# A change to a kernel

A Trainium2 kernel in raw Bass. Each change is traced through the code before it is run; then its result is given, and at the end why.

## The inputs

The reference program's inputs, by name, type and shape:

~~~text
x: float32 [128, 128, 64]
adj: float32 [128, 128, 128]
nodemask: float32 [128, 128]
L0_gnn_W1: float32 [128, 192]
L0_gnn_b1: float32 [192]
L0_gnn_W2: float32 [192, 64]
L0_gnn_b2: float32 [64]
L1_gnn_W0: float32 [64, 128]
L1_gnn_b0: float32 [128]
L1_gnn_W1: float32 [128, 128]
L1_gnn_b1: float32 [128]
L1_gnn_W2: float32 [128, 128]
L1_gnn_b2: float32 [128]
L1_gnn_Wout: float32 [128, 64]
L1_gnn_bout: float32 [64]
L2_gnn_weight: float32 [64, 64]
L2_gnn_bias: float32 [64]
L2_gnn_gamma: float32 [64]
L2_gnn_beta: float32 [64]
L3_gnn_t: float32 []
L3_gnn_W1: float32 [128, 64]
L3_gnn_b1: float32 [64]
L3_gnn_W2: float32 [64, 64]
L3_gnn_b2: float32 [64]
L3_gnn_E1: float32 [128, 64]
L3_gnn_be1: float32 [64]
L3_gnn_E2: float32 [64, 1]
L3_gnn_be2: float32 [1]
~~~

## The kernel

This version passes the check below. Parts that the changes do not touch are left out, as marked.

~~~python
import concourse.bass as bass
from concourse import mybir
from contextlib import ExitStack
F32 = mybir.dt.float32
F16 = mybir.dt.float16
I32 = mybir.dt.int32
ALU = mybir.AluOpType
ACT = mybir.ActivationFunctionType
AX = mybir.AxisListType
def gnn_stack_kernel(nc, a, out):
    B, N, F = a["x"].shape
    H = a["L0_gnn_W2"].shape[0]
    D1 = a["L1_gnn_W0"].shape[1]
    GS = 4
    NG = B // GS
    NI = NG // 2
    SU = 4
    SC = 2 * SU
    SS = 3
    SB = 2
    SW = 256
    MAXR = -(-N // SC)
    MINC = 2
    NC = MAXR - MINC
    MAXC = MAXR
    DIV, SH = 21846, 16
    EPS = 1e-5
    KEY = 257.0
    XC = 512
    NXC = B * F // XC
    GX = XC // F
    ctx = ExitStack()
    with ctx:
        def sb(name, shape, dt=F32):
            return ctx.enter_context(nc.sbuf_tensor(name, shape, dt))
        def sem(name):
            return ctx.enter_context(nc.semaphore(name))
# ... lines 38 to 90 left out
        CH = SC * N
# ... lines 92 to 95 left out
        def place(size):
            places[0] += size
            assert places[0] <= 2 * (B * F + 4 * XC)
            return work[:, places[0] - size:places[0]]
# ... lines 100 to 144 left out
        slots = ctx.enter_context(nc.psum_tensor("slot_banks", [N, 4 * 512], F32))
        bank = [slots[:, n * 512:(n + 1) * 512] for n in range(4)]
        bank += [ctx.enter_context(nc.psum_tensor(f"bank{n}", [N, 512], F32)) for n in range(4, 8)]
# ... lines 148 to 170 left out
        def row(ap, n):
            return ap.rearrange("(a n) -> a n", a=1)
        def spread(ap, n):
            return ap.unsqueeze(0).broadcast_to([N, n])
# ... lines 175 to 192 left out
        ALL_W = 16 * len(loads)
        def load_adj(eng, g, p):
            eng.dma_start(adj_in[:, p, :].rearrange("i (b j) -> i b j", j=N), adj_v[:, ds(GS * g, GS), :])\
               .then_inc(s_adj[p], 16)
        def layernorm_std(act, n):
            act.wait_ge(s_var64, n)
            nc.scalar.activation(std[:, :], var[:, :], ACT.Sqrt, bias=eps_col[:, 0:1], scale=1.0 / F)\
              .then_inc(s_std, 1)
# ... lines 201 to 216 left out
        def stats(b):
            return nc.vector.bn_stats(bn6[:, ds(b, 1), :].rearrange("p a t -> p (a t)"), x[:, ds(b * F, F)])
        with nc.Block() as block:
            @block.sync
            def _(sp):
                load_adj(sp, 0, 0)
                for n in range(4):
                    sp.dma_start(x3[:, 32 * n:32 * n + 32, :], x_v[:, 32 * n:32 * n + 32, :]).then_inc(s_x[n], 16)
                load_adj(sp, 1, 1)
                for dst, src in loads:
                    sp.dma_start(dst, src).then_inc(s_w, 16)
# ... lines 228 to 257 left out
            def _(act):
                for dst, src in loads0:
                    act.dma_start(dst, src).then_inc(s_w0, 16)
                act.wait_ge(s_const, 1)
                layernorm_std(act, 1)
            @block.tensor
            def _(pe):
                pe.wait_ge(s_const, 1)
                pe.wait_ge(s_w0, ALL_W0)
                nc.tensor.transpose(bank[0][:, 0:N], nm_in[:, :], ident[:, :]).then_inc(s_nmT, 1)
                pe.wait_ge(s_nm, 1)
                nc.tensor.matmul(bank[1][:, 0:B], ones[:, :], nm[:, :], start=True, stop=True).then_inc(s_cnt, 1)
# ... lines 270 to 273 left out
                def settled(ins):
                    steps[0] += 1
                    ins.then_inc(s_vstep, 1)
                    dve.wait_ge(s_vstep, steps[0])
# ... lines 278 to 280 left out
                def x_stats(n):
                    dve.wait_ge(s_x[n], 16)
                    for b in range(n * B // 4, (n + 1) * B // 4):
                        last = stats(b)
                    last.then_inc(s_bn, 1)
# ... lines 286 to 322 left out
        s_rows = sem("rows_per_candidate_made")
        s_sum = sem("rows_per_candidate_summed")
        s_nop = sem("slot_count_step")
        s_n = sem("slot_counts_ready")
        s_st = sem("first_host_rows_made")
        s_first = sem("first_host_rows_copied")
        s_host = sem("host_rows_ready")
# ... lines 330 to 350 left out
        s_hmT = sem("sum_transpose_copied")
        s_W2 = sem("layer0_update_made")
        s_x0 = sem("x_updated_layer0")
        s_bn0 = sem("layer1_stats_made")
        pT, pU, pSmall = bank[6][:, 0:2 * N], bank[7][:, 0:F], bank[7][:, F:F + GS * NC]
        pA3, pDeg, pH, pAC = bank[5], bank[4], bank[4], bank[6]
        def unit(pair, first, count):
            return slots[:, pair * SU * SW:(pair + 1) * SU * SW].rearrange("p (t c) -> p t c", c=SW)[:, first:first + count, 0:H]
        def known(v):
            return isinstance(v, int)
        def pe_adj(pe, g, p, use):
            pe.wait_ge(s_adj[p], use * 16 + 16)
            pe.wait_ge(s_hostT, g)
            pe.wait_ge(s_h, g + 1)
            for q in range(GS):
                last = nc.tensor.transpose(pA3[:, q * N:(q + 1) * N], adj_in[:, p, q * N:(q + 1) * N], ident[:, :])
            last.then_inc(s_adjTp, 1)
            for q in range(GS):
                last = nc.tensor.transpose(pH[0:F, q * N:(q + 1) * N], h0[:, q * F:(q + 1) * F], ident[:, :])
            last.then_inc(s_hTp, 1)
        def pe_rank(pe, g, p):
            pe.wait_ge(s_mask, g + 1)
            pe.wait_ge(s_hT, g + 1)
            nc.tensor.matmul(pA3[:, :], rankw[:, :], mask[:, p, :], start=True, stop=True)
            nc.tensor.matmul(pDeg[F:F + 1, :], ones16[:, 0:1], mask[:, p, :], start=True, stop=True)\
              .then_inc(s_rank, 1)
        def pe_degrees(pe, g, p):
            pe.wait_ge(s_mask, g + 1)
            pe.wait_ge(s_host, g)
            for q in range(GS):
                last = nc.tensor.matmul(pSmall[:, q:q + 1], mask[:, p, q * N:(q + 1) * N], ones16[:, 0:1],
                                        start=True, stop=True)
            last.then_inc(s_dc, 1)
        def pe_sum_rows(pe, g):
            pe.wait_ge(s_rows, g + 1)
            nc.tensor.matmul(pSmall, ones16[:, :], rows_or[:, :, :].rearrange("p q c -> p (q c)"),
                             start=True, stop=True).then_inc(s_sum, 1)
        def pe_first_rows(pe, g):
            pe.wait_ge(s_n, g + 1)
            nc.tensor.matmul(pSmall[:, 0:GS], before16[:, :], pieces[:, :], start=True, stop=True).then_inc(s_st, 1)
        def pe_rank_nodes(pe, g, p):
            pe.wait_ge(s_rs, g + 1)
            for q in range(GS):
                last = nc.tensor.matmul(pA3[:, q * N:(q + 1) * N], mask[:, p, q * N:(q + 1) * N], rankw[:, :],
                                        start=True, stop=True)
            last.then_inc(s_rkT, 1)
        def pe_host_ranks(pe, g, p):
            pe.wait_ge(s_rankT, g + 1)
            pe.wait_ge(s_host, g + 1)
            pe.wait_ge(s_deg, g + 1)
            for q in range(GS):
                cols = slice(q * N, (q + 1) * N)
                nc.tensor.matmul(pA3[:, cols], rankT[:, cols], host[:, p, cols], start=True, stop=False)
                nc.tensor.matmul(pA3[:, cols], ones16[0:1, :], row_slots[:, :], start=False, stop=True)
                last = nc.tensor.matmul(pH[:, cols], host[:, p, cols], ident16[:, :], start=True, stop=True)
            last.then_inc(s_hr, 1)
        def pe_ac(pe, b, g, p, q):
            pe.wait_ge(s_hT, g + 1)
            pe.wait_ge(s_hi, b)
            if not (known(b) and b < 4):
                pe.wait_ge(s_hmT, b - 3)
            nc.tensor.matmul(pAC[:, 0:2 * H], hT0[:, p, q * N:(q + 1) * N], wac[:, :], start=True, stop=True)\
              .then_inc(s_AC, 1)
        def pe_transpose_sum(pe, b, g, p, q):
            pe.wait_ge(s_hm, b + 1)
            pe.wait_ge(s_hostT, g + 1)
            if not (known(b) and b + 4 > B):
                pe.wait_ge(s_hi, b + 4)
            else:
                pe.wait_ge(s_hmT, b)
            part = hostT[:, p, q * N:(q + 1) * N]
            nc.tensor.matmul(pT[:, 0:N], hm[:, q % 2, 0:N], ident[:, :], start=True, stop=False, is_transpose=True)
            nc.tensor.matmul(pT[:, 0:N], hm2[:, q % 2, 0:N], part, start=False, stop=True)
            nc.tensor.matmul(pT[0:H - N, N:2 * N], hm[:, q % 2, N:H], ident[:, :], start=True, stop=False,
                             is_transpose=True)
            nc.tensor.matmul(pT[0:H - N, N:2 * N], hm2[:, q % 2, N:H], part, start=False, stop=True)\
              .then_inc(s_T, 1)
        def pe_update(pe, b, g, p, q):
            pe.wait_ge(s_hmT, b + 1)
            pe.wait_ge(s_deg, g + 1)
            pe.wait_ge(s_x0, b)
            if known(b) and b == 0:
                pe.wait_ge(s_n, 2)
            nc.tensor.matmul(pU, hmTa[:, q % 2, :], w2a[:, :], start=True, stop=False)
            nc.tensor.matmul(pU, hmTb[:, p, q * N:(q + 1) * N], w2b[:, :], start=False, stop=True).then_inc(s_W2, 1)
        def pe_seeds(pair, count, node, q):
            for t in range(0, count, SB):
                n = min(SB, count - t)
                for e, part in enumerate((ac_hi, ac_lo)):
                    nc.tensor.matmul(unit(pair, t, n), node, part[:, q, 0:H].unsqueeze(1).broadcast_to([N, n, H]),
                                     start=(e == 0), stop=False)
        def pe_gathers(pair, count, hot, q):
            for t in range(count):
                for e, part in enumerate((ac_hi, ac_lo)):
                    last = nc.tensor.matmul(unit(pair, t, 1), hot(t), part[:, q, H:2 * H].unsqueeze(1),
                                            start=False, stop=(e == 1 and (t % SB == SB - 1 or t == count - 1)))
            return last
        def pe_half(pe, k, q, at, cnt):
            pair = (q + k) % 2
            pe_seeds(pair, SU, ident16[:, :], q)
            if k == 0:
                pe.wait_ge(s_G, cnt)
            pe_gathers(pair, SU, lambda t: onehot[:, ds(at + (k * SU + t) * N, N)], q).then_inc(s_done[k], 1)
        def pe_slots(pe, b, g, u, q, regs, between):
            cnt, prev, pos = regs
            def next_chunk():
                pe.reg_mov(prev, cnt)
                pe.reg_add(cnt, cnt, 1)
                pe.reg_alu(pos, pos, CH, ALU.bitwise_xor)
                return pe.snap(pos, min_val=0, max_val=CH)
            pe.wait_ge(s_lo, b + 1)
            pe.wait_ge(s_n, g + 1)
            n = pe.value_load(chunks[0:1, ds(b, 1)], min_val=1, max_val=NC + 1)
            at = next_chunk()
            if not (known(b) and b == 0):
                pe.wait_ge(s_free[1], prev)
            pe_half(pe, 0, q, at, cnt)
            if not (known(b) and b == 0):
                pe.wait_ge(s_free2, b)
            pe_half(pe, 1, q, at, cnt)
            with pe.Fori(0, n):
                at = next_chunk()
                pe.wait_ge(s_free[0], prev)
                pe_half(pe, 0, q, at, cnt)
                pe.wait_ge(s_free[1], prev)
                pe_half(pe, 1, q, at, cnt)
            between()
            pe.wait_ge(s_host, g + 1)
            pe.wait_ge(s_free[0], cnt)
            pe_seeds(q % 2, SS, host[:, u, q * N:(q + 1) * N], q)
            pe.wait_ge(s_G2, b + 1)
            pe_gathers(q % 2, SS, lambda t: onehot2[:, t * N:(t + 1) * N], q).then_inc(s_done2, 1)
        def around(i, body, *more):
            for u in range(2):
                g = 2 * i + u
                for q in range(GS):
                    nxt = None if known(g) and g == NG - 1 else g + 1
                    body(8 * i + 4 * u + q, g, u, q, nxt, 1 - u, i if u == 0 else i + 1)
        def all_iterations(eng, body, prefetch_back_edge=False):
            around(0, body)
            with nc.Fori(1, NI - 1, engines=bass.OrderedEngineSet([eng.engine]),
                         hint_back_edge=prefetch_back_edge) as i:
                around(i, body)
            around(NI - 1, body)
        def group_of(b, g, u, q, back):
            r = q - back
            if 0 <= r < GS:
                return g, u, r
            return (g - 1, 1 - u, r + GS) if r < 0 else (g + 1, 1 - u, r - GS)
        def act_adj(act, g, p):
            act.wait_ge(s_adjTp, g + 1)
            nc.scalar.activation(adjT[:, ds(g * (GS * N), GS * N)], pA3[:, :], ACT.Copy)
            nc.scalar.activation(sgn[:, :], pA3[:, :], ACT.Sign).then_inc(s_sg, 1)
            act.wait_ge(s_sg, g + 1)
            nc.scalar.activation(mask[:, p, :], sgn[:, :], ACT.Relu).then_inc(s_mask, 1)
            act.wait_ge(s_hTp, g + 1)
            nc.scalar.activation(hT0[0:F, p, :], pH[0:F, :], ACT.Copy).then_inc(s_hT, 1)
        def act_h(act, g):
            act.wait_ge(s_hTp, g)
            for q in range(GS):
                last = nc.scalar.activation(h0[:, q * F:(q + 1) * F], x[:, ds((g * GS + q) * F, F)], ACT.Relu,
                                            bias=nmr[:, ds(g * GS + q, 1)], scale=rstd[:, ds(g * GS + q, 1)])
            last.then_inc(s_h, 1)
        def act_rank(act, g, p):
            act.wait_ge(s_rank, g + 1)
            for t in range(SC):
                last = nc.scalar.activation(rs[:, p, :, t, :], pA3[:, :].rearrange("p (q j) -> p q j", q=GS),
                                            ACT.Copy, bias=-float(t))
            last.then_inc(s_rs, 1)
        def act_rank_nodes(act, g):
            act.wait_ge(s_rkT, g + 1)
            act.wait_ge(s_first, g + 1)
            for q in range(GS):
                cols = slice(q * N, (q + 1) * N)
                last = nc.scalar.activation(rankT[:, cols], pA3[:, cols], ACT.Identity, bias=shift[:, q:q + 1])
            last.then_inc(s_rankT, 1)
        def act_host_ranks(act, g, p):
            act.wait_ge(s_hr, g + 1)
            nc.scalar.activation(ranks2[:, :], pA3[:, :], ACT.Copy)
            nc.scalar.activation(hostT[:, p, :], pH[:, :], ACT.Copy).then_inc(s_hostT, 1)
            act.wait_ge(s_hostT, g + 1)
            for t in range(SS):
                last = nc.scalar.activation(rs2[:, p, :, t, :], ranks2[:, :].rearrange("p (q j) -> p q j", q=GS),
                                            ACT.Copy, bias=-float(t))
            last.then_inc(s_rs2, 1)
        def act_degrees(act, g, p, updates):
            act.wait_ge(s_rank, g + 1)
            if updates is not None:
                act.wait_ge(s_W2, updates)
            nc.scalar.activation(hmTb[F:F + 1, p, :], pDeg[F:F + 1, :], ACT.Copy).then_inc(s_deg, 1)
        def act_ac(act, b, q):
            act.wait_ge(s_AC, b + 1)
            if not (known(b) and b < 2):
                act.wait_ge(s_lo, b - 1)
                act.wait_ge(s_pads, b - 1)
            nc.scalar.activation(ac32[:, q % 2, :], pAC[:, 0:2 * H], ACT.Copy)
            nc.scalar.activation(ac_hi[:, q, :], pAC[:, 0:2 * H], ACT.Copy).then_inc(s_hi, 1)
        def act_pads(act, b, g, p, q):
            act.wait_ge(s_n, g + 1)
            act.wait_ge(s_hi, b + 1)
            if not (known(b) and b < 4):
                act.wait_ge(s_free2, b - 3)
            nc.scalar.activation(pads[:, q, :], ac32[:, q % 2, 0:H], ACT.Relu,
                                 scale=neg_pad[:, p, q:q + 1]).then_inc(s_pads, 1)
        def act_sum(act, b, p, q):
            act.wait_ge(s_T, b + 1)
            nc.scalar.activation(hmTa[:, q % 2, :], pT[:, 0:N], ACT.Copy, scale=unscale[:, 0:1])
            nc.scalar.activation(hmTb[0:H - N, p, q * N:(q + 1) * N], pT[0:H - N, N:2 * N], ACT.Copy,
                                 scale=unscale[0:H - N, 0:1]).then_inc(s_hmT, 1)
        def dve_rows(dve, g):
            v = nc.vector
            dve.wait_ge(s_dc, g + 1)
            v.tensor_scalar(degp[:, :], pSmall[:, 0:GS], float(SS - 1), None, ALU.add).then_inc(s_nop, 1)
            dve.wait_ge(s_nop, 12 * g + 1)
            v.tensor_tensor(over[:, :, :], degp[:, :].unsqueeze(2).broadcast_to([N, GS, NC]),
                            cand[:, :].unsqueeze(1).broadcast_to([N, GS, NC]), ALU.subtract).then_inc(s_nop, 1)
            dve.wait_ge(s_nop, 12 * g + 2)
            v.tensor_scalar(over_i[:, :, :], over[:, :, :], float(SS - 1), float(DIV), ALU.max, ALU.mult)\
             .then_inc(s_nop, 1)
            dve.wait_ge(s_nop, 12 * g + 3)
            v.tensor_scalar(rows_i[:, :, :], over_i[:, :, :], SH, None, ALU.arith_shift_right).then_inc(s_nop, 1)
            dve.wait_ge(s_nop, 12 * g + 4)
            v.tensor_copy(rows_or[:, :, :], rows_i[:, :, :]).then_inc(s_rows, 1)
        def dve_counts(dve, g, p):
            v = nc.vector
            dve.wait_ge(s_sum, g + 1)
            v.tensor_scalar(over[:, :, :], pSmall.rearrange("p (q c) -> p q c", q=GS), float(N), None, ALU.is_gt)\
             .then_inc(s_nop, 1)
            dve.wait_ge(s_nop, 12 * g + 5)
            v.tensor_reduce(nfull[:, :], over[:, :, :], AX.X, ALU.add).then_inc(s_nop, 1)
            dve.wait_ge(s_nop, 12 * g + 6)
            v.tensor_scalar(chunks[:, ds(g * GS, GS)], nfull[0:1, :], 1.0, None, ALU.add)
            v.tensor_scalar(own[:, :], nfull[:, :], float(SC), float(SC * MINC), ALU.mult, ALU.add).then_inc(s_nop, 1)
            dve.wait_ge(s_nop, 12 * g + 7)
            v.tensor_tensor(left[:, :], degp[:, :], own[:, :], ALU.subtract).then_inc(s_nop, 1)
            dve.wait_ge(s_nop, 12 * g + 8)
            v.tensor_scalar(left_i[:, :], left[:, :], float(SS - 1), float(DIV), ALU.max, ALU.mult).then_inc(s_nop, 1)
            dve.wait_ge(s_nop, 12 * g + 9)
            v.tensor_scalar(pieces_i[:, :], left_i[:, :], SH, None, ALU.arith_shift_right).then_inc(s_nop, 1)
            dve.wait_ge(s_nop, 12 * g + 10)
            v.tensor_copy(pieces[:, :], pieces_i[:, :])
            v.scalar_tensor_tensor(out=pad[:, :], in0=pieces_i[:, :], scalar=-float(SS), in1=left[:, :],
                                   op0=ALU.mult, op1=ALU.add).then_inc(s_nop, 1)
            dve.wait_ge(s_nop, 12 * g + 11)
            v.tensor_scalar(neg_pad[:, p, :], pad[:, :], -float(SS - 1), 1.0 / SU, ALU.add, ALU.mult).then_inc(s_n, 1)
        def dve_first_rows(dve, g, p):
            dve.wait_ge(s_st, g + 1)
            dve.wait_ge(s_host, g)
            nc.vector.tensor_copy(start[:, :], pSmall[:, 0:GS])
            nc.vector.tensor_tensor(end[:, :], pSmall[:, 0:GS], pieces[:, :], ALU.add)
            nc.vector.scalar_tensor_tensor(out=shift[:, :], in0=pSmall[:, 0:GS], scalar=float(SS), in1=own[:, :],
                                           op0=ALU.mult, op1=ALU.subtract).then_inc(s_first, 1)
            dve.wait_ge(s_first, g + 1)
            for q in range(GS):
                nc.vector.tensor_scalar(host[:, p, q * N:(q + 1) * N], row16[:, :], start[:, q:q + 1], None, ALU.is_ge)
            for q in range(GS):
                last = nc.vector.tensor_scalar(past[:, q * N:(q + 1) * N], row16[:, :], end[:, q:q + 1], None, ALU.is_ge)
            last.then_inc(s_nop, 1)
            dve.wait_ge(s_nop, 12 * g + 12)
            nc.vector.tensor_tensor(host[:, p, :], host[:, p, :], past[:, :], ALU.subtract).then_inc(s_host, 1)
        def dve_onehot(dve, ranks, key, pos):
            dve.reg_alu(pos, pos, CH, ALU.bitwise_xor)
            at = dve.snap(pos, min_val=0, max_val=CH)
            nc.vector.tensor_scalar(onehot[:, ds(at, CH)], ranks.rearrange("p t j -> p (t j)"),
                                    slot_key[:, ds(key, 1)], None, ALU.is_equal).then_inc(s_G, 1)
        def dve_shared_onehot(dve, g, u, q):
            dve.wait_ge(s_rs2, g + 1)
            nc.vector.tensor_scalar(onehot2, rs2[:, u, q, :, :].rearrange("p t j -> p (t j)"),
                                    slot_key[:, 0:1], None, ALU.is_equal).then_inc(s_G2, 1)
        def dve_half(k, q, first):
            sums = acc[:, q, :].rearrange("p (t h) -> p t h", t=SU)
            before = pads[:, q, :].unsqueeze(1).broadcast_to([N, SU, H]) if first else sums
            nc.vector.scalar_tensor_tensor(out=sums, in0=unit((q + k) % 2, 0, SU), scalar=0.0, in1=before,
                                           op0=ALU.min, op1=ALU.add).then_inc(s_free[k], 1)
        def dve_slots(dve, b, g, u, q, regs, halfway, after):
            cnt, prev, pos, count_reg = regs
            n = dve.snap(count_reg, min_val=1, max_val=NC + 1)
            dve.reg_add(cnt, cnt, 1)
            dve.wait_ge(s_pads, b + 1)
            dve.wait_ge(s_done[0], cnt)
            dve_half(0, q, True)
            with dve.Fori(0, n) as c:
                dve_onehot(dve, rs[:, u, q, :, :], c + 1, pos)
                dve.reg_mov(prev, cnt)
                dve.reg_add(cnt, cnt, 1)
                dve.wait_ge(s_done[1], prev)
                dve.wait_ge(s_free[0], prev)
                dve_half(1, q, False)
                dve.wait_ge(s_done[0], cnt)
                dve.wait_ge(s_free[1], prev)
                dve_half(0, q, False)
            halfway()
            dve_shared_onehot(dve, g, u, q)
            dve.wait_ge(s_done[1], cnt)
            dve.wait_ge(s_free[0], cnt)
            dve_half(1, q, False)
            if not (known(b) and b == B - 1):
                g1, p1, q1 = group_of(b, g, u, q, -1)
                dve.wait_ge(s_rs, g1 + 1)
                dve_onehot(dve, rs[:, p1, q1, :, :], 0, pos)
                dve.wait_ge(s_n, g1 + 1)
                dve.reg_load(count_reg, chunks[0:1, ds(b + 1, 1)])
            if not (known(b) and b < 2):
                dve.wait_ge(s_hm, b - 1)
            dve.wait_ge(s_done2, b + 1)
            nc.vector.tensor_scalar(acc2[:, q % 2, :].rearrange("p (t h) -> p t h", t=SS), unit(q % 2, 0, SS),
                                    0.0, None, ALU.min).then_inc(s_free2, 1)
            after()
        def dve_update(dve, b):
            xb = x[:, ds(b * F, F)]
            dve.wait_ge(s_x0, b)
            dve.wait_ge(s_W2, b + 1)
            nc.vector.tensor_tensor(xb, pU, xb, ALU.add).then_inc(s_x0, 1)
            if not (known(b) and b == 0):
                stats(b - 1)
        def pool_low(pool, b, q):
            pool.wait_ge(s_hi, b + 1)
            nc.gpsimd.tensor_tensor(ac_lo[:, q, :], ac32[:, q % 2, :], ac_hi[:, q, :], ALU.subtract)\
              .then_inc(s_lo, 1)
        def pool_sum(pool, b, q):
            pool.wait_ge(s_free2, b + 1)
            nc.gpsimd.tensor_tensor(acc[:, q, 0:2 * H], acc[:, q, 0:2 * H], acc[:, q, 2 * H:4 * H], ALU.add)
            shared = acc2[:, q % 2, :]
            nc.gpsimd.tensor_tensor(shared[:, 0:H], shared[:, 0:H], shared[:, H:2 * H], ALU.add).then_inc(s_half, 1)
            pool.wait_ge(s_half, b + 1)
            nc.gpsimd.tensor_tensor(hm[:, q % 2, :], acc[:, q, 0:H], acc[:, q, H:2 * H], ALU.add)
            nc.gpsimd.tensor_tensor(hm2[:, q % 2, :], shared[:, 0:H], shared[:, 2 * H:3 * H], ALU.add).then_inc(s_hm, 1)
        with nc.Block() as block:
            @block.sync
            def _(sp):
                with sp.Fori(1, NI) as i:
                    for p in range(2):
                        sp.wait_ge(s_adjTp, 2 * i + p - 1)
                        load_adj(sp, 2 * i + p, p)
            @block.tensor
            def _(pe):
                regs = [pe.alloc_register(f"pe_{r}") for r in ("own_chunk", "own_chunk_before", "onehot_place")]
                pe.reg_mov(regs[0], 0)
                pe.reg_mov(regs[2], 0)
                pe_adj(pe, 0, 0, 0)
                pe_rank(pe, 0, 0)
                pe_degrees(pe, 0, 0)
                pe_ac(pe, 0, 0, 0, 0)
                pe_sum_rows(pe, 0)
                pe_ac(pe, 1, 0, 0, 1)
                pe_first_rows(pe, 0)
                pe_rank_nodes(pe, 0, 0)
                pe_host_ranks(pe, 0, 0)
                def step(b, g, u, q, nxt, p, use):
                    if nxt is not None:
                        if q == 0:
                            pe_adj(pe, nxt, p, use)
                        if q == 3:
                            pe_rank_nodes(pe, nxt, p)
                    if not (known(b) and b + 2 >= B):
                        pe_ac(pe, b + 2, *group_of(b, g, u, q, -2))
                    def between():
                        if not (known(b) and b < 1):
                            pe_transpose_sum(pe, b - 1, *group_of(b, g, u, q, 1))
                        if not (known(b) and b < 2):
                            pe_update(pe, b - 2, *group_of(b, g, u, q, 2))
                        if nxt is not None:
                            if q == 0:
                                pe_rank(pe, nxt, p)
                                pe_degrees(pe, nxt, p)
                            if q == 1:
                                pe_sum_rows(pe, nxt)
                            if q == 2:
                                pe_first_rows(pe, nxt)
                            if q == 3:
                                pe_host_ranks(pe, nxt, p)
                    pe_slots(pe, b, g, u, q, regs, between)
                all_iterations(pe, step)
                pe_transpose_sum(pe, B - 1, NG - 1, 1, 3)
                pe_update(pe, B - 2, NG - 1, 1, 2)
                pe_update(pe, B - 1, NG - 1, 1, 3)
            @block.scalar
            def _(act):
                act_h(act, 0)
                act_adj(act, 0, 0)
                act_h(act, 1)
                act_rank(act, 0, 0)
                act_degrees(act, 0, 0, None)
                act_ac(act, 0, 0)
                act_ac(act, 1, 1)
                act_pads(act, 0, 0, 0, 0)
                act_rank_nodes(act, 0)
                act_host_ranks(act, 0, 0)
                def step(b, g, u, q, nxt, p, use):
                    if nxt is not None:
                        if q == 0:
                            act_adj(act, nxt, p)
                        if q == 1:
                            act_rank(act, nxt, p)
                        if q == 2:
                            act_degrees(act, nxt, p, None if known(nxt) and nxt < 2 else GS * nxt - GS)
                    if not (known(b) and b + 2 >= B):
                        act_ac(act, b + 2, (q + 2) % GS)
                    if not (known(b) and b + 1 >= B):
                        act_pads(act, b + 1, *group_of(b, g, u, q, -1))
                    if q == 1 and not (known(g) and g + 2 >= NG):
                        act_h(act, g + 2)
                    if nxt is not None and q == 3:
                        act_rank_nodes(act, nxt)
                    if not (known(b) and b < 1):
                        act_sum(act, b - 1, *group_of(b, g, u, q, 1)[1:])
                    if nxt is not None and q == 3:
                        act_host_ranks(act, nxt, p)
                all_iterations(act, step)
                act_sum(act, B - 1, 1, 3)
            @block.vector
            def _(dve):
                regs = [dve.alloc_register(f"dve_{r}")
                        for r in ("own_chunk", "own_chunk_before", "onehot_place", "later_chunks")]
                dve.reg_mov(regs[0], 0)
                dve.reg_mov(regs[2], 0)
                dve_rows(dve, 0)
                dve_counts(dve, 0, 0)
                dve_first_rows(dve, 0, 0)
                dve.wait_ge(s_rs, 1)
                dve_onehot(dve, rs[:, 0, 0, :, :], 0, regs[2])
                dve.wait_ge(s_n, 1)
                dve.reg_load(regs[3], chunks[0:1, 0:1])
                def step(b, g, u, q, nxt, p, use):
                    def halfway():
                        if not (known(b) and b < 3):
                            dve_update(dve, b - 3)
                    def after():
                        if nxt is not None:
                            if q == 0:
                                dve_rows(dve, nxt)
                            if q == 1:
                                dve_counts(dve, nxt, p)
                            if q == 2:
                                dve_first_rows(dve, nxt, p)
                    dve_slots(dve, b, g, u, q, regs, halfway, after)
                all_iterations(dve, step, prefetch_back_edge=True)
                for b in range(B - 3, B):
                    dve_update(dve, b)
                dve.wait_ge(s_x0, B)
                stats(B - 1).then_inc(s_bn0, 1)
            @block.gpsimd
            def _(pool):
                pool_low(pool, 0, 0)
                pool_low(pool, 1, 1)
                def step(b, g, u, q, nxt, p, use):
                    if not (known(b) and b + 2 >= B):
                        pool_low(pool, b + 2, (q + 2) % GS)
                    pool_sum(pool, b, q)
                all_iterations(pool, step)
        s_hn1 = [sem(f"l1_h_normalised{u}") for u in range(2)]
        s_p1 = [sem(f"l1_stage_done{u}") for u in range(2)]
        s_c1 = [sem(f"l1_stage_copied{u}") for u in range(2)]
        s_t1 = [sem(f"l1_update_step{u}") for u in range(2)]
        s_bn1 = sem("layer2_stats_made")
        ST = 7
        s_one = sem("l1_ones_set")
        h1 = work[:, 0:4 * GS * (F + 1)].bitcast(F32).rearrange("p (u q f) -> p u q f", u=2, q=GS)
        aggT = work[0:F + 1, 4 * GS * (F + 1):4 * GS * (F + 1) + 4 * GS * N].bitcast(F32)\
            .rearrange("p (u j) -> p u j", u=2)
        def norm_h1(u, b, q):
            ins = nc.scalar.activation(h1[:, u, q, 0:F], x[:, ds((b + q) * F, F)], ACT.Relu,
                                       bias=nmr[:, ds(b + q, 1)], scale=rstd[:, ds(b + q, 1)])
            if q == GS - 1:
                ins.then_inc(s_hn1[u], 1)
        def l1_bank(u, st):
            return bank[4 * u + (2 if st == ST - 1 else st % 2)]
        def norm_graph(s_done, u, b, q, last):
            ins = nc.scalar.activation(hn[:, u, (q + 1) * F:(q + 2) * F], x[:, ds((b + q) * F, F)], ACT.Relu,
                                       bias=nmr[:, ds(b + q, 1)], scale=rstd[:, ds(b + q, 1)])
            if last:
                ins.then_inc(s_done, 1)
        def grp(u, i):
            return 2 * i + u
        with nc.Block() as block:
            @block.tensor
            def _(pe):
                turn = [pe.alloc_register(f"l1_turn{u}") for u in range(2)]
                for u in range(2):
                    pe.reg_mov(turn[u], 1)
                pe.wait_ge(s_w, ALL_W)
                pe.wait_ge(s_one, 1)
                with pe.Fori(0, NI) as i:
                    for st in range(ST):
                        for u in range(2):
                            ps = l1_bank(u, st)
                            b0 = GS * grp(u, i)
                            pe.wait_ge(s_c1[u], ST * i + st)
                            if st == 0:
                                pe.wait_ge(s_hn1[u], turn[u])
                                pe.reg_add(turn[u], turn[u], 1)
                            if st == 1:
                                last = nc.tensor.matmul(ps[:, :], l1w0[:, :], aggT[:, u, :], start=True, stop=True)
                            for q in range(GS if st != 1 else 0):
                                cols = slice(q * N, (q + 1) * N)
                                if st == 0:
                                    last = nc.tensor.matmul(ps[0:F + 1, cols], h1[:, u, q, :],
                                                            adjT[:, ds((b0 + q) * N, N)], start=True, stop=True)
                                elif st in (3, 5):
                                    last = nc.tensor.matmul(ps[:, cols], msg[:, u, cols],
                                                            adjT[:, ds((b0 + q) * N, N)], start=True, stop=True)
                                elif st in (2, 4):
                                    w = l1w1 if st == 2 else l1w2
                                    last = nc.tensor.matmul(ps[:, cols], hid[:, u, cols], w[:, :], start=True, stop=True)
                                else:
                                    last = nc.tensor.matmul(ps[:, q * F:(q + 1) * F], hid[:, u, cols], l1wo[:, :],
                                                            start=True, stop=True)
                            last.then_inc(s_p1[u], 1)
            @block.scalar
            def _(act):
                layernorm_std(act, 2)
                act.wait_ge(s_ln, 2)
                for u in range(2):
                    for q in range(GS):
                        norm_h1(u, GS * u, q)
                def group_pair(i, more):
                    for st in range(ST):
                        for u in range(2):
                            ps = l1_bank(u, st)
                            if st in (0, 1, 3, 5):
                                act.wait_ge(s_p1[u], ST * i + st + 1)
                            if st == 0:
                                nc.scalar.activation(aggT[:, u, :], ps[0:F + 1, :], ACT.Copy).then_inc(s_c1[u], 1)
                            elif st in (1, 3, 5):
                                nc.scalar.activation(hid[:, u, :], ps[:, :], ACT.Relu).then_inc(s_c1[u], 1)
                            elif more:
                                for q in {2: (0,), 4: (1,), 6: (2, 3)}[st]:
                                    norm_h1(u, GS * grp(u, i + 1), q)
                with act.Fori(0, NI - 1) as i:
                    group_pair(i, True)
                group_pair(NI - 1, False)
            @block.gpsimd
            def _(pool):
                nc.gpsimd.memset(h1[:, :, :, F:F + 1], 1.0).then_inc(s_one, 1)
            @block.vector
            def _(dve):
                dve.wait_ge(s_bn0, 1)
                layernorm_scales(dve, 2)
                dve.wait_ge(s_w, ALL_W)
                def pair_stats(i, first, count):
                    for e in range(first, first + count):
                        last = stats(2 * GS * i + e)
                    return last
                def group_pair(i, before):
                    for st in (2, 4):
                        for u in range(2):
                            dve.wait_ge(s_p1[u], ST * i + st + 1)
                            bias = l1b1 if st == 2 else l1b2
                            nc.vector.tensor_tensor(
                                msg[:, u, :].rearrange("p (q d) -> p q d", q=GS),
                                l1_bank(u, st)[:, :].rearrange("p (q d) -> p q d", q=GS),
                                bias[:, :].unsqueeze(1).broadcast_to([N, GS, D1]), ALU.add).then_inc(s_c1[u], 1)
                        if before is not None:
                            if st == 2:
                                for u in range(2):
                                    dve.wait_ge(s_t1[u], 2 * i)
                            last = pair_stats(before, 0 if st == 2 else GS, GS)
                            if st == 4:
                                last.then_inc(s_bn1, 1)
                    up3 = [upd[:, u, :].rearrange("p (q f) -> p q f", q=GS) for u in range(2)]
                    for u in range(2):
                        dve.wait_ge(s_p1[u], ST * i + ST)
                        nc.vector.tensor_tensor(up3[u], l1_bank(u, ST - 1)[:, 0:GS * F].rearrange("p (q f) -> p q f", q=GS),
                                                l1bo[:, :].unsqueeze(1).broadcast_to([N, GS, F]), ALU.add)\
                          .then_inc(s_c1[u], 1)
                    for u in range(2):
                        dve.wait_ge(s_c1[u], ST * i + ST)
                        nc.vector.tensor_tensor(up3[u], up3[u],
                                                nm[:, ds(GS * grp(u, i), GS)].unsqueeze(2).broadcast_to([N, GS, F]),
                                                ALU.mult).then_inc(s_t1[u], 1)
                    for u in range(2):
                        xg = x[:, ds(GS * grp(u, i) * F, GS * F)]
                        dve.wait_ge(s_t1[u], 2 * i + 1)
                        nc.vector.tensor_tensor(xg, xg, upd[:, u, :], ALU.add).then_inc(s_t1[u], 1)
                group_pair(0, None)
                with dve.Fori(1, NI) as i:
                    group_pair(i, i - 1)
                for u in range(2):
                    dve.wait_ge(s_t1[u], 2 * NI)
                pair_stats(NI - 1, 0, 2 * GS).then_inc(s_bn1, 1)
        s_hn2 = [sem(f"l2_h_normalised{u}") for u in range(2)]
        s_p2 = [sem(f"l2_stage_done{u}") for u in range(2)]
        s_c2 = [sem(f"l2_stage_copied{u}") for u in range(2)]
        s_q2 = [sem(f"l2_squares_made{u}") for u in range(2)]
        s_n2 = [sem(f"l2_row_sums_made{u}") for u in range(2)]
        with nc.Block() as block:
            @block.tensor
            def _(pe):
                with pe.Fori(0, NI) as i:
                    for st in range(2):
                        for u in range(2):
                            ps = bank[4 * u + st]
                            b0 = GS * grp(u, i)
                            if st > 0:
                                pe.wait_ge(s_c2[u], 2 * i + st)
                            if st == 0:
                                pe.wait_ge(s_hn2[u], i + 1)
                            for q in range(GS):
                                cols = slice(q * N, (q + 1) * N)
                                if st == 0:
                                    hq = hn[:, u, (q + 1) * F:(q + 2) * F]
                                    nc.tensor.matmul(ps[0:F, cols], hq, adjT[:, ds((b0 + q) * N, N)],
                                                     start=True, stop=False)
                                    last = nc.tensor.matmul(ps[0:F, cols], hq, ident[:, :], start=False, stop=True)
                                else:
                                    last = nc.tensor.matmul(ps[:, q * F:(q + 1) * F], hT[:, u, cols], l2w[:, :],
                                                            start=True, stop=True)
                            last.then_inc(s_p2[u], 1)
            @block.scalar
            def _(act):
                layernorm_std(act, 3)
                act.wait_ge(s_ln, 3)
                for u in range(2):
                    for q in range(GS):
                        norm_graph(s_hn2[u], u, GS * u, q, q == GS - 1)
                def group_pair(i, more):
                    if more:
                        for u in range(2):
                            act.wait_ge(s_p2[u], 2 * i + 1)
                            for q in range(GS):
                                norm_graph(s_hn2[u], u, GS * grp(u, i + 1), q, q == GS - 1)
                    for u in range(2):
                        b0 = GS * grp(u, i)
                        act.wait_ge(s_p2[u], 2 * i + 2)
                        nc.scalar.activation(y[:, ds(b0 * F, GS * F)], bank[4 * u + 1][:, 0:GS * F], ACT.Copy)
                        act.wait_ge(s_n2[u], i)
                        nc.scalar.activation(upd[:, u, :], bank[4 * u + 1][:, 0:GS * F], ACT.Square)\
                          .then_inc(s_c2[u], 1)
                with act.Fori(0, NI - 1) as i:
                    group_pair(i, True)
                group_pair(NI - 1, False)
            @block.vector
            def _(dve):
                dve.wait_ge(s_bn1, NI)
                layernorm_scales(dve, 3)
                with dve.Fori(0, NI) as i:
                    for u in range(2):
                        dve.wait_ge(s_p2[u], 2 * i + 1)
                        nc.vector.tensor_copy(hT[0:F, u, :], bank[4 * u][0:F, :]).then_inc(s_c2[u], 1)
                    for u in range(2):
                        dve.wait_ge(s_c2[u], 2 * i + 2)
                        nc.vector.tensor_reduce(ss[:, ds(GS * grp(u, i), GS)],
                                                upd[:, u, :].rearrange("p (q f) -> p q f", q=GS), AX.X, ALU.add)\
                          .then_inc(s_n2[u], 1)
# ... lines 995 to 1011 left out
        AHEAD = 3
        blk, block_mask = tmp[0:GX, 0, :], tmp[0:GX, 1, :]
        def yc(c):
            return y[:, ds(c * XC, XC)]
        def xc(c):
            return x[:, ds(c * XC, XC)]
        def g3(ap):
            return ap.rearrange("p (g f) -> p g f", f=F)
        def per_graph(t, c):
            return t[:, ds(c * GX, GX)].unsqueeze(2).broadcast_to([N, GX, F])
        def per_feature(t):
            return t.unsqueeze(1).broadcast_to([N, GX, F])
        def normalise(eng, ops, k):
            with eng.Fori(0, NXC // 2) as n:
                c = 2 * n + k
                ops.tensor_tensor(g3(yc(c)), g3(yc(c)), per_graph(ss, c), ALU.mult).then_inc(s_y[k], 1)
        def centre(eng, ops, k):
            with eng.Fori(0, NXC // 2) as n:
                c = 2 * n + k
                ops.tensor_tensor(g3(yc(c)), g3(yc(c)), per_feature(stat[:, 1, :]), ALU.subtract).then_inc(s_d[k], 1)
# ... lines 1032 to 1051 left out
                def settled(ins):
                    steps[0] += 1
                    ins.then_inc(s_vb, 1)
                    dve.wait_ge(s_vb, steps[0])
# ... lines 1056 to 1075 left out
                def scale(c):
                    v.tensor_tensor(g3(yc(c)), g3(yc(c)), per_feature(stat[:, 5, :]), ALU.mult).then_inc(s_ya, 1)
                def chunk_stats(c):
                    dve.wait_ge(s_xn[c % 2], c // 2 + 1)
                    for e in range(GX):
                        last = stats(c * GX + e)
                    last.then_inc(s_bn2, 1)
# ... lines 1083 to 1126 left out
                def shift_chunk(c):
                    pool.wait_ge(s_ya, c + 1)
                    g.tensor_tensor(g3(yc(c)), g3(yc(c)), per_feature(beta[:, :]), ALU.add).then_inc(s_yb, 1)
# ... lines 1130 to 1174 left out
                def group_pair(i, more):
                    for u in range(2):
                        act.wait_ge(s_p3[u], 3 * i + 2)
                        nc.scalar.activation(hT[0:F, u, :], bank[4 * u + 1][0:F, :], ACT.Tanh, bias=l3b1[:, 0:1])\
                          .then_inc(s_c3[u], 1)
                        if more:
                            for v, q in ((0, 0),) if u == 0 else ((0, 1), (0, 2), (0, 3), (1, 0), (1, 1), (1, 2), (1, 3)):
                                norm_graph(s_hn3[v], v, GS * grp(v, i + 1), q, q == GS - 1)
# ... lines 1183 to 1186 left out
            def _(dve):
                with dve.Fori(0, NI) as i:
                    for u in range(2):
                        dve.wait_ge(s_p3[u], 3 * i + 1)
                        nc.vector.tensor_copy(msg[:, u, :], bank[4 * u][:, :]).then_inc(s_c3[u], 1)
                    for u in range(2):
                        dve.wait_ge(s_p3[u], 3 * i + 3)
                        dve.wait_ge(s_out[u], 16 * i)
                        nc.vector.tensor_tensor(upd[:, u, :], bank[4 * u + 2][:, 0:GS * F],
                                                x[:, ds(GS * grp(u, i) * F, GS * F)], ALU.add).then_inc(s_c3[u], 1)
            @block.sync
            def _(sp):
                with sp.Fori(0, NI) as i:
                    for u in range(2):
                        sp.wait_ge(s_c3[u], 3 * i + 3)
                        sp.dma_start(out_v[:, ds(GS * grp(u, i), GS), :],
                                     upd[:, u, :].rearrange("p (q f) -> p q f", q=GS)).then_inc(s_out[u], 16)
                for u in range(2):
                    sp.wait_ge(s_out[u], 16 * NI)
_INS = ["x", "adj", "nodemask", "L0_gnn_W1", "L0_gnn_b1", "L0_gnn_W2", "L0_gnn_b2",
# ... lines 1207 to 1209 left out
_OUTS = [((128, 128, 64), "float32")]
def kernel(**inputs):
# ... lines 1212 to 1217 left out
    for name in _INS:
        v = _np.ascontiguousarray(inputs[name])
        arrays[f"in_{name}_dram"] = v
        args[name] = nc.dram_tensor(f"in_{name}_dram", v.shape, _mybir.dt.from_np(v.dtype), kind="ExternalInput").ap()
    outs = [nc.dram_tensor(f"out_{i}_dram", s, _mybir.dt.from_np(_np.dtype(d)), kind="ExternalOutput").ap()
# ... lines 1223 to 1227 left out
~~~

## The check

Each version is built for the chip and then run in the instruction-level simulator with its race detector on. The run must end, and the outputs must be finite and agree with the reference within bounds. A version can fail by a data race, a semaphore race, a deadlock, NaN or inf, wrong values, a read of memory that it has not written, or a refusal by the build. The simulator fills memory that was never written with NaN and refuses most reads of bytes that still belong to an earlier tile.

## Change 1, to the kernel above

~~~diff
--- before.py
+++ after.py
@@ -622,7 +622,7 @@
             before = pads[:, q, :].unsqueeze(1).broadcast_to([N, SU, H]) if first else sums
             nc.vector.scalar_tensor_tensor(out=sums, in0=unit((q + k) % 2, 0, SU), scalar=0.0, in1=before,
                                            op0=ALU.min, op1=ALU.add).then_inc(s_free[k], 1)
-        def dve_slots(dve, b, g, u, q, regs, halfway, after):
+        def dve_slots(dve, b, g, u, q, regs, halfway, late):
             cnt, prev, pos, count_reg = regs
             n = dve.snap(count_reg, min_val=1, max_val=NC + 1)
             dve.reg_add(cnt, cnt, 1)
@@ -640,22 +640,22 @@
                 dve.wait_ge(s_free[1], prev)
                 dve_half(0, q, False)
             halfway()
-            dve_shared_onehot(dve, g, u, q)
             dve.wait_ge(s_done[1], cnt)
             dve.wait_ge(s_free[0], cnt)
             dve_half(1, q, False)
+            dve_shared_onehot(dve, g, u, q)
             if not (known(b) and b == B - 1):
                 g1, p1, q1 = group_of(b, g, u, q, -1)
                 dve.wait_ge(s_rs, g1 + 1)
                 dve_onehot(dve, rs[:, p1, q1, :, :], 0, pos)
                 dve.wait_ge(s_n, g1 + 1)
                 dve.reg_load(count_reg, chunks[0:1, ds(b + 1, 1)])
+            late()
             if not (known(b) and b < 2):
                 dve.wait_ge(s_hm, b - 1)
             dve.wait_ge(s_done2, b + 1)
             nc.vector.tensor_scalar(acc2[:, q % 2, :].rearrange("p (t h) -> p t h", t=SS), unit(q % 2, 0, SS),
                                     0.0, None, ALU.min).then_inc(s_free2, 1)
-            after()
         def dve_update(dve, b):
             xb = x[:, ds(b * F, F)]
             dve.wait_ge(s_x0, b)
@@ -704,6 +704,11 @@
                             pe_rank_nodes(pe, nxt, p)
                     if not (known(b) and b + 2 >= B):
                         pe_ac(pe, b + 2, *group_of(b, g, u, q, -2))
+                    if nxt is not None:
+                        if q == 1:
+                            pe_sum_rows(pe, nxt)
+                        if q == 2:
+                            pe_first_rows(pe, nxt)
                     def between():
                         if not (known(b) and b < 1):
                             pe_transpose_sum(pe, b - 1, *group_of(b, g, u, q, 1))
@@ -711,12 +716,8 @@
                             pe_update(pe, b - 2, *group_of(b, g, u, q, 2))
                         if nxt is not None:
                             if q == 0:
+                                pe_degrees(pe, nxt, p)
                                 pe_rank(pe, nxt, p)
-                                pe_degrees(pe, nxt, p)
-                            if q == 1:
-                                pe_sum_rows(pe, nxt)
-                            if q == 2:
-                                pe_first_rows(pe, nxt)
                             if q == 3:
                                 pe_host_ranks(pe, nxt, p)
                     pe_slots(pe, b, g, u, q, regs, between)
@@ -773,17 +774,25 @@
                 dve.reg_load(regs[3], chunks[0:1, 0:1])
                 def step(b, g, u, q, nxt, p, use):
                     def halfway():
+                        if nxt is not None:
+                            if q == 1:
+                                dve.wait_ge(s_sum, nxt + 1)
+                            if q == 2:
+                                dve.wait_ge(s_st, nxt + 1)
                         if not (known(b) and b < 3):
                             dve_update(dve, b - 3)
-                    def after():
+                    def late():
                         if nxt is not None:
                             if q == 0:
                                 dve_rows(dve, nxt)
                             if q == 1:
+                                if not (known(b) and b < 2):
+                                    dve.wait_ge(s_W2, b - 1)
                                 dve_counts(dve, nxt, p)
                             if q == 2:
+                                dve.wait_ge(s_W2, b - 1)
                                 dve_first_rows(dve, nxt, p)
-                    dve_slots(dve, b, g, u, q, regs, halfway, after)
+                    dve_slots(dve, b, g, u, q, regs, halfway, late)
                 all_iterations(dve, step, prefetch_back_edge=True)
                 for b in range(B - 3, B):
                     dve_update(dve, b)
~~~

### Trace

1. Hunks in order.
- `dve_slots`: parameter `after` becomes `late`.
- `dve_shared_onehot` (writes `onehot2`, reads `rs2`, increments `s_G2`) moves behind the last `dve_half(1, ...)`.
- The callback moves from behind the `s_free2` instruction to in front of the waits on `s_hm` and `s_done2`.
- PE step: `pe_sum_rows` (q=1) and `pe_first_rows` (q=2), both writing `pSmall` in bank 7, move from `between` to before `pe_slots`.
- `pe_degrees` (bank 7, `s_dc`) now precedes `pe_rank` (banks 5 and 4, `s_rank`).
- DVE `halfway`: new waits on `s_sum` (q=1) and `s_st` (q=2), before `dve_update(b - 3)`.
- DVE `late`: new waits `s_W2 >= b - 1` at q=1 (b≥2) and at q=2.

2. Bank 7 holds both `pU` and `pSmall`. The Trainium skill says that a PE write and a Vector read of one bank and quadrant collide even at different columns, so every PE write must be ordered against every DVE read. PE writers are `pe_update`, `pe_degrees`, `pe_sum_rows` and `pe_first_rows`. DVE readers are `dve_update`, `dve_rows`, `dve_counts` and `dve_first_rows`.

3. First trip, b=0, q=0, nxt=1. `between` on PE has no update, then `pe_degrees(1)`. Could it meet the reads of `dve_first_rows(0)`? It waits `s_host >= 1`, set after those reads. DVE `late` runs `dve_rows(1)` after `s_dc >= 2`. No PE write to bank 7 lies between that and the next `pe_sum_rows(1)`, which waits `s_rows >= 2`, beyond the only `pSmall` read of `dve_rows`.

4. b=1, q=1. PE writes `pSmall` at the start of the step. DVE `halfway` waits `s_sum >= 2` and has no update. `late` skips the `s_W2` wait because b<2, and `dve_counts(1)` reads bank 7. Which PE write could overlap? `between` at b=1 has no `pe_update`. Step 2 starts with `pe_first_rows(1)`, held by `s_n >= 2`, the last increment of `dve_counts(1)`. `pe_update(0)` in `between` of step 2 also carries `pe.wait_ge(s_n, 2)`. Ordered.

5. b=2, q=2. `pe_first_rows(1)` is followed on PE by `pe_update(0)`, which waits `s_x0 >= 0` and so is unrestrained by DVE updates. Could it overlap `dve_first_rows(1)`? The new `dve.wait_ge(s_W2, b - 1)` is `s_W2 >= 1`, the completion of `pe_update(0)`. The next writer, `pe_update(1)` in step 3, waits `s_x0 >= 1`, given by `dve_update(0)` in `halfway` of step 3, behind the reads on DVE. That leaves no overlap.

6. Middle group, g=5, steps 20 to 23.
- b=20: `dve_update(17)` waits `s_W2 >= 18`. `pe_update(18)` waits `s_x0 >= 18`, the end of that read. `pe_degrees(6)` follows on PE, and `dve_rows(6)` waits `s_dc >= 7`, which follows the update in PE order; the skill states that matmuls start and complete in program order.
- b=21: `pe_sum_rows(6)` waits `s_rows >= 7`. Does it overlap `dve_update(18)` in `halfway` of 21? The new `dve.wait_ge(s_sum, nxt + 1)` comes first, so no. `pe_update(19)` waits `s_x0 >= 19`, after `dve_update(18)`. `dve_counts(6)` waits `s_W2 >= 20`, after `pe_update(19)`.
- b=22: `pe_first_rows(6)` waits `s_n >= 7`. `dve_update(19)` follows the wait `s_st >= 7`. `pe_update(20)` waits `s_x0 >= 20`. `dve_first_rows(6)` waits `s_W2 >= 21`, so it reads after that update.
- b=23: `pe_update(21)` waits `s_x0 >= 21`, from `dve_update(20)` in the same step, behind the `pSmall` reads.
Every adjacent pair is ordered.

7. Does `pe_update` destroy pending `pSmall` data, now that it sits between `pe_sum_rows` and the read? Its `start=True` clears written bits in the bank, not data, and it writes only columns 0 to F-1. The `pSmall` groups are single finished matmuls, so nothing is accumulated onto later. In `pe_update` itself no other start falls between its two matmuls. Values survive.

8. Deadlock for the early `pe_sum_rows`: PE at the start of step 21 needs `s_rows >= 7` from DVE `late(20)`. That needs `s_dc`, issued in PE `between(20)`, and `s_done[1]` of step 20. `late(20)` also comes before the DVE wait on `s_done2`, which PE has already served or will serve in step 20: PE there needs `s_host >= 6`, `s_free[0]` and `s_G2 >= 21`, and `s_G2` now follows `dve_half(1)`, whose needs (`s_done[1]`, `s_free[0]`) precede `between`. No cycle.

9. The `s_W2 >= 20` wait in `late(21)`: `pe_update(19)` is in `between(21)`. It needs `s_hmT >= 20` from `act_sum(19)`, in ACT step 20, and `s_x0 >= 19`, given in `halfway(21)` already. Before it, `pe_transpose_sum(20)` needs `s_hm >= 21`, so `s_free2 >= 21` from DVE step 20, finished, and `s_hi >= 24` from `act_ac(23)`. That needs `pe_ac(23)` at the start of PE step 21, whose `s_hmT >= 20` comes from ACT step 20, and `s_pads >= 22`, `s_lo >= 22`, both of earlier steps. ACT step 21 starts with `act_rank(6)`, needing `s_rank >= 7` from `between(20)`. None needs `s_free2 >= 22`, which DVE has yet to give.

10. For q=2: PE at the start of step 22 waits `s_n >= 7` from `late(21)`, just shown reachable. `act_degrees(6)` waits `s_W2 >= 20`, from `between(21)`. `late(22)` needs `s_W2 >= 21` from `between(22)`; the chain is the same, one step on. PE half 1 of step 23 waits `s_free2 >= 23`, after `late(22)`, which needs nothing of PE step 23.

11. Buffers written earlier by the callback. `host[:, p, :]` for group 6 was last read for group 4 in PE step 19; DVE has passed `s_done[1]` of step 22. The current shared seeds read `host[:, u, ...]`, the other half. `neg_pad[:, p]` was last read for group 4 by `act_pads(19)` in ACT step 18; DVE waited `s_pads >= 22` in step 21. `shift` was last read by `act_rank_nodes(5)` in ACT step 19, and DVE waited `s_pads >= 23` first. `rows_or` was last read by a PE matmul in step 17, and `pieces` in step 18, by a PE matmul and then by `dve_first_rows(5)` on DVE. `chunks` for group 6 has other columns than the loaded ones. These close.

12. `onehot2` written later: its previous readers ended at `s_done2 >= b`, awaited in step b-1. PE reads only after `s_G2 >= b + 1`. The first-chunk `dve_onehot` keeps its place behind `s_done[1]`, and `s_G` order is unchanged.

13. Swap of `pe_degrees` and `pe_rank`: `pe_degrees` reads `mask` under its own `s_mask` wait. `pe_rank` keeps waits on `s_mask` and `s_hT`, so banks 5 and 4 are free of ACT reads. `dve_rows` uses nothing of `pe_rank`. ACT waits `s_rank` directly.

14. The `s_nop` thresholds: rows, counts and first rows still run in that order per group, 12 increments, so `12 * g + k` still matches. Each new wait watches a counter raised by PE alone. Group 31 has `nxt` None, so no wait for a missing 33rd round; group 30 in the last peeled pair waits `s_sum >= 32`, which PE supplies. At q=3 the `s_n >= nxt + 1` needed for the next group was given at q=1.

15. The left-out declarations do not bear on these orders. No new operand or allocation appears. The riskiest new access is the DVE read of `pSmall` in `late`, now with a `pe_update` issued between writer and reader; `dve.wait_ge(s_W2, b - 1)` closes its start and the `s_x0` wait in `pe_update` its end. The early `pe_sum_rows` and `pe_first_rows` are held off `dve_update` by the waits in `halfway`. No fault was found, so the forecast is that the version passes.

Verdict before the run: it passes the check (chance of passing: 91 in 100).

### Result

The version passed the check. It also gave the right result on a Trainium2 chip.

## Why change 1 passed

A near version failed with a data race:

~~~text
PsumBankConflict: PSUM bank conflict (core 0): DVE READ(bank7) and the earlier PE WRITE(bank7) both use PSUM bank 7, partitions 0-31, and nothing orders them: the earlier instruction is PE instruction #229 and engine DVE is only synchronized with PE instructions through #223.
Prior Instruction I-1003 :  PE Matmult out=[dt.float32@bank7_set:[[512, 128], [1, 64]]] in=[dt.float32@w2b_set:[[64, 65], [1, 64]], dt.float32@hmTb_set:[[1024, 65], [1, 128]]] start_tensor_calc=False stop_tensor_calc=True tile_size=(128, 128) tile_position=(0, 0)  update:S[layer0_update_made]++1
[cut]
~~~

From that version to this one:

~~~diff
--- before.py
+++ after.py
@@ -787,6 +787,9 @@
                                 dve_rows(dve, nxt)
                             if q == 1:
+                                if not (known(b) and b < 2):
+                                    dve.wait_ge(s_W2, b - 1)
                                 dve_counts(dve, nxt, p)
                             if q == 2:
+                                dve.wait_ge(s_W2, b - 1)
                                 dve_first_rows(dve, nxt, p)
                     dve_slots(dve, b, g, u, q, regs, halfway, late)
~~~

The easiest break is PSUM bank 7, which holds both `pU` and `pSmall`. In the kernel before the change, `after()` stood behind `dve.wait_ge(s_done2, b + 1)`. PE raises `s_done2` after `between()`, so that wait also ordered the DVE reads of `pSmall` behind `pe_update`. `late()` runs before that wait and loses this cover. The two `dve.wait_ge(s_W2, b - 1)` lines restore it: `pe_update(b - 2)` brings `s_W2` to b - 1. The next update is held by `pe.wait_ge(s_x0, b)`, which `dve_update` meets only in the next step.

The near version lacks exactly these waits. Its message names the `w2b` matmul, which updates `layer0_update_made`, as PE #229, with DVE synchronized only through #223. From the code, the six matmuls behind the last `s_done[1]` increment are four in `pe_transpose_sum` and two in `pe_update`, which fits 223 + 6 = 229. The reader is likely `dve_first_rows(1)` at b=2; the message does not name it.

The deciding rule is the message's: two engines use one bank and partitions with nothing ordering them. The Trainium skill also says that different columns of one bank and quadrant still collide. The waits in `halfway` keep the moved `pe_sum_rows` and `pe_first_rows` off `dve_update`; removing those is not run.

The trace in hindsight. Steps 5 and 6 decided it: the `s_W2` wait orders the `pSmall` reads behind `pe_update`, and `s_x0` holds back the next update. The near run confirms that this pair is unordered without the wait. Steps 8 to 10 rightly found no cycle, and the completed run settles that doubt. Step 7's claim that the `pSmall` values survive the update's `start=True` agrees with the correct outputs. Recounted: `s_W2 >= 20` at b=21, `s_W2 >= 21` at b=22, `s_sum >= 32` for the last prepared group, and 12 `s_nop` increments per group all hold. Step 15 sets the left-out declarations aside, and no order traced rests on them.

To carry over. When a PSUM read moves ahead of a semaphore wait, list every write to that bank that the wait also covered, including writes to other columns by other helpers. Check that a new wait names the last such write and that the following write is held until the read ends.
